# A change to a kernel

A Trainium2 kernel in raw Bass. Each change is traced through the code before it is run; then its result is given, and at the end why.

## The inputs

From the reference program:

~~~python
kernel_name = 'mk_gnn_ffn_d4_gnn_r32_be2b57'
~~~

The reference program's inputs, by name, type and shape:

~~~text
x: float32 [625, 768]
src: int32 [20000]
dst: int32 [20000]
L0_gnn_W1s: float32 [768, 768]
L0_gnn_b1s: float32 [768]
L0_gnn_W1d: float32 [768, 768]
L0_gnn_b1d: float32 [768]
L0_gnn_attn1: float32 [8, 96]
L0_gnn_ln1_w: float32 [768]
L0_gnn_ln1_b: float32 [768]
L0_gnn_Wos: float32 [768, 768]
L0_gnn_bos: float32 [768]
L0_gnn_Wod: float32 [768, 768]
L0_gnn_bod: float32 [768]
L0_gnn_attno: float32 [1, 768]
L0_gnn_lno_w: float32 [768]
L0_gnn_lno_b: float32 [768]
L0_ffn_router_w: float32 [768, 8]
L0_ffn_router_b: float32 [8]
L0_ffn_w1: float32 [8, 768, 3072]
L0_ffn_b1: float32 [8, 3072]
L0_ffn_w2: float32 [8, 3072, 768]
L0_ffn_b2: float32 [8, 768]
L1_gnn_W1: float32 [1024, 768]
L1_gnn_att_src1: float32 [8, 128]
L1_gnn_att_dst1: float32 [8, 128]
L1_gnn_b1: float32 [1024]
L1_gnn_W2: float32 [768, 1024]
L1_gnn_att_src2: float32 [1, 768]
L1_gnn_att_dst2: float32 [1, 768]
L1_gnn_b2: float32 [768]
L1_ffn_w_in: float32 [128, 768]
L1_ffn_g_in: float32 [768]
L1_ffn_w_out: float32 [768, 64]
L1_ffn_g_out: float32 [64]
L2_gnn_W: float32 [768, 768]
L2_gnn_b: float32 [768]
L2_ffn_gate_w: float32 [768, 6]
L2_ffn_gate_b: float32 [6]
L2_ffn_w1: float32 [6, 768, 96]
L2_ffn_b1: float32 [6, 96]
L2_ffn_w2: float32 [6, 96, 768]
L2_ffn_b2: float32 [6, 768]
L3_gnn_W1: float32 [768, 768]
L3_gnn_a_src1: float32 [4, 192]
L3_gnn_a_dst1: float32 [4, 192]
L3_gnn_b1: float32 [768]
L3_gnn_W2: float32 [768, 768]
L3_gnn_a_src2: float32 [4, 192]
L3_gnn_a_dst2: float32 [4, 192]
L3_gnn_b2: float32 [768]
L3_ffn_router_w: float32 [8, 768]
L3_ffn_router_b: float32 [8]
L3_ffn_expert_w: float32 [8, 768, 768]
L3_ffn_expert_b: float32 [8, 768]
~~~

## The kernel

This version passes the check below. Parts that the changes do not touch are left out, as marked.

~~~python
from contextlib import ExitStack
import numpy as np
import concourse.bass as bass
from concourse import mybir
F32 = mybir.dt.float32
BF16 = mybir.dt.bfloat16
F16 = mybir.dt.float16
F32R = mybir.dt.float32r
I32 = mybir.dt.int32
U32 = mybir.dt.uint32
ACT = mybir.ActivationFunctionType
ALU = mybir.AluOpType
AX_X = mybir.AxisListType.X
P = 128
SPLIT = 112
N = 625
R = 125
T = N // R
D = 768
KD = D // P
# ... lines 21 to 29 stand in the diff
NG = FF // (P * FC)
G1 = KD * FC * P + FC
G2 = FC * D
# ... lines 33 to 54 left out
HEADS = [
# ... lines 56 to 79 left out
def build(nc, ins, out):
    ctx = ExitStack()
    with ctx:
        def sb(name, shape, dt=F32):
            return ctx.enter_context(nc.sbuf_tensor(name, shape, dt))
        def sem(name):
            return ctx.enter_context(nc.semaphore(name))
        def wait(eng, s, value):
            if isinstance(value, int) and value <= 0:
                return
            eng.wait_ge(s, value)
        src_rows = nc.dram_tensor("src_rows", [N, GW], F32, kind="Internal").ap()
        logits8 = nc.dram_tensor("logits8", [N * N + 1, 8], F32, kind="Internal").ap()
# ... lines 93 to 98 stand in the diff
            w1s = early.enter_context(nc.sbuf_tensor("w1s", [P, 2, 2, G2], F32R))
            w2s = early.enter_context(nc.sbuf_tensor("w2s", [P, 2, 2, G2], F32R))
            hid2 = early.enter_context(nc.sbuf_tensor("hid2", [P, 2, 2, FC * TU], F32R))
# ... lines 102 to 105 left out
        WB = sb("WB", [P, 2 * 6144])
        O = sb("O", [P, T, 1024])
        F = sb("F", [P, T, 1024])
        PB = sb("PB", [P, 3840])
        X = sb("X", [R, T, D])
        XN = sb("XN", [P, T, D])
        XT = sb("XT", [P, 8, N])
        C = sb("C", [P, T, N])
        NEG = sb("NEG", [P, T, N])
        W = sb("W", [P, 4, N])
        PT = sb("PT", [P, 2, T, R])
        idx = sb("idx", [P, 2 * ES], I32)
# ... lines 118 to 124 stand in the diff
        iota8 = sb("iota8", [P, 8])
        stats = sb("stats", [R, T, 2, 6])
        mv = sb("mv", [R, T, 2])
# ... lines 128 to 139 left out
        dots = sb("dots", [P, EU, 8])
        lgr = sb("lgr", [P, EU, 8])
# ... lines 142 to 151 left out
        ones = sb("ones", [P, P])
# ... lines 153 to 155 left out
        before = sb("before", [R, R])
# ... lines 157 to 166 left out
        b1c = sb("b1c", [P, 2, FC])
        Fz = F[:, :, :].rearrange("p t c -> p (t c)")
        Oz = O[:, :, :].rearrange("p t c -> p (t c)")
# ... lines 170 to 176 stand in the diff
        source = idx[:, 0:ES]
        chunk = idx[:, ES:2 * ES]
        Wz = W[:, :, :].rearrange("p a b -> p (a b)")
        PTz = PT[:, :, :, :].rearrange("p a b c -> p (a b c)")
        ge, inb, run = [Wz[:, 400 * k:400 * k + 393].bitcast(F16)[:, 0:T * ET].rearrange("p (b t) -> p b t", b=T)
                        for k in range(3)]
        spread = Wz[:, 1200:1200 + T * ET].rearrange("p (b t) -> p b t", b=T)
        tile_of, place_in, src1, dst1 = [F[:, k, GW:GW + ET] for k in range(4)]
        qgap = [F[:, k, GW + 160:GW + 224].bitcast(F16) for k in range(2)]
        ohq = [(O if b < 15 else F)[:, b % 15 // 3 if b < 15 else 4, GW + 64 * (b % 3):GW + 64 * (b % 3) + 64].bitcast(F16)
# ... lines 187 to 198 stand in the diff
        wlin = [WB[:, 6144 * u:6144 * (u + 1)] for u in range(2)]
        TMP = W[:, :, :].rearrange("p a b -> p (a b)")[0:R, 0:1024]
        TMP2 = W[:, :, :].rearrange("p a b -> p (a b)")[0:R, 1024:2048]
        uw3 = [C[:, :, :].rearrange("p t n -> p (t n)")[:, 0:G3], NEG[:, :, :].rearrange("p t n -> p (t n)")[:, 0:G3]]
        hidT = WB[0:64, 3072:3072 + N].rearrange("p (t n) -> p t n", t=T)
# ... lines 204 to 207 left out
        uw2 = [PB[:, G2 * u:G2 * (u + 1)] for u in range(2)]
        yT = XTz[:, 0:KD * TU].rearrange("p (k n) -> p k n", k=KD)
        picked = WB[0:R, 0:2 * T * D].rearrange("p (k t d) -> p k t d", k=2, t=T)
        def mask(of=None):
            return (of or NEG)[0:R, :, :].rearrange("p t n -> p (t n)")
        def par(slot, width, w=None):
# ... lines 214 to 220 stand in the diff
        s_rowt = sem("row_counts_ready")
        s_roff = sem("row_offsets_in_psum")
        s_place = sem("edge_places_ready")
        s_qg = sem("place_gaps_ready")
        s_q = sem("place_onehots_ready")
        s_val = sem("tile_values_ready")
        s_pm = sem("edges_moved")
        s_sorted = sem("sorted_edges_ready")
# ... lines 229 to 235 stand in the diff
        s_low = sem("low_values_ready")
        s_zeroed = sem("logit_tables_zeroed")
        s_blank = sem("blank_rows_ready")
        s_zslots = sem("slot_tables_zeroed")
        s_oh = sem("onehots_ready")
        s_ohu = sem("onehots_used")
        s_cnt = sem("counts_ready")
# ... lines 243 to 255 left out
        s_line = sem("linear_evacuated")
        s_frow = sem("table_rows_ready")
        s_tab = sem("tables_written")
        s_gat = [sem(f"rows_gathered{u}") for u in range(EU)]
        s_gc = sem("source_rows_copied")
        s_ng = sem("node_gaps_ready")
        s_ohs = sem("source_onehots_ready")
        s_mul = sem("edge_products_ready")
        s_hd = sem("edge_head_sums_ready")
        s_lg = sem("edge_logits_ready")
        s_sc = sem("edge_logits_scattered")
        s_alt = [sem(f"edge_logits_in_table{k}") for k in range(2)]
# ... lines 268 to 348 left out
        block = ctx.enter_context(nc.Block())
# ... lines 350 to 367 left out
        def _(sp):
            def in_two(out, rows, sem):
                for a, b in ((0, SPLIT), (SPLIT, R)):
                    sp.dma_start(out(a, b), rows(a, b)).then_inc(sem, 16)
# ... lines 372 to 378 left out
            def fill_tables():
                sp.wait_ge(s_zero, 1)
                zeros = NEG[:, :, :].rearrange("p t n -> p (t n)")
# ... lines 382 to 385 left out
                sp.wait_ge(s_low, 1)
                for table in tables1:
# ... lines 388 to 393 stand in the diff
            def router(n):
                if n:
# ... lines 396 to 398 left out
                sp.dma_start(rb[:, 0:N_EXP[n]], ins[ROUTERS[n][1]].to_broadcast([R, N_EXP[n]])).then_inc(s_rw, 16)
                sp.dma_start(mixb[0:N_EXP[n], :], ins[MIXB[n]]).then_inc(s_rw, 16)
            sp.dma_start(idx[:, 0:2 * ET], ins["edges"].rearrange("p t k -> p (t k)")).then_inc(s_idx, 16)
            sp.dma_start(iota, ins["iota"]).then_inc(s_idx, 16)
            sp.dma_start(ident[:], ins["ident"]).then_inc(s_idx, 16)
# ... lines 404 to 408 left out
            for g in range(2):
# ... lines 410 to 415 left out
                    sp.wait_ge(s_zslots, SLOTS0)
                    linear_weights(3)
# ... lines 418 to 423 stand in the diff
                        if t >= 2:
                            sp.wait_ge(s_lm, 8 * (t - 1))
                        tile = logits8[0:N * N].rearrange("(t p n) h -> t p n h", t=T, p=R)[t]
                        in_two(lambda a, b: ltile[a:b, t % 2], lambda a, b: tile[a:b], s_lt[t % 2])
                else:
                    for k, table in enumerate(tables1):
                        sp.wait_ge(s_alt[k], 16 * ((ES + 1 - k) // 2))
# ... lines 431 to 444 left out
            def unit_loads(u):
# ... lines 446 to 449 left out
                then = sp.value_load(uexp[0:1, bass.ds(u + 1, 1)], min_val=0, max_val=7)
# ... lines 451 to 478 left out
            sp.dma_start(WB[:, 0:768], ins["L1_ffn_w_in"]).then_inc(s_bw, 16)
            sp.dma_start(WB[0:64, 768:1536], ins["L1_ffn_w_out"]).then_inc(s_bw, 16)
# ... lines 481 to 485 left out
            sp.dma_start(WB[:, 0:3456], ins["L2_ffn_w1"]).then_inc(s_m2w, 16)
            sp.dma_start(WB[0:96, 3456:3456 + 4608], ins["L2_ffn_w2"]).then_inc(s_m2w, 16)
            sp.dma_start(WB[0:96, 8064:8070], ins["L2_ffn_b1"]).then_inc(s_m2w, 16)
# ... lines 489 to 507 left out
        def _(pool):
# ... lines 509 to 536 left out
            def edges(g):
                pool.wait_ge(s_tab, 32 * T * (g + 1))
                pool.wait_ge(s_line, 4 * T * (g + 1))
                if g == 0:
                    pool.wait_ge(s_sorted, 1)
                for i in range(ES + LAG):
                    if i < ES:
                        gathers(i)
                    if g == 0 and i == LAG:
                        pool.wait_ge(s_zeroed, LOGITS0)
                    if i >= LAG:
                        scatter(i - LAG, g)
            pool.memset(NEG[:], 0.0).then_inc(s_zero, 1)
            pool.memset(C[:], NEGBIG).then_inc(s_low, 1)
# ... lines 551 to 553 left out
            pool.wait_ge(s_blank, 1)
            pool.wait_ge(s_lm, 8)
            for table, units in ((slot_rows, NU + 1), (slot_outs, NU)):
                flat = table.rearrange("(a p b) d -> a p (b d)", a=units, p=P)
                for a in range(units):
                    pool.dma_start(flat[a], blank).then_inc(s_zslots, 16)
# ... lines 560 to 582 left out
            for k in range(2):
                for t in range(T):
                    pool.indirect_dma_start(
                        out=picked[:, k, t, :], out_offset=None, in_=slot_outs,
                        in_offset=bass.IndirectOffsetOnAxis(ap=slots[:, k, t:t + 1], axis=0)).then_inc(s_yg[k], 16)
# ... lines 588 to 590 left out
        def _(pe):
            def row_offsets():
                pe.wait_ge(s_rowt, 1)
                pe.matmul(PS[:, 7, 0:T], earlier, tally[:, 0, 0:T], start=True, stop=True)
                pe.matmul(PS[:, 7, 8:8 + T], ones[:], tally[:, 0, 0:T], start=True, stop=True).then_inc(s_roff, 1)
            def move_edges(a, b):
                pe.wait_ge(s_trc, 2 * T)
                for t in range(a, min(b, ET)):
                    pe.wait_ge(s_q, t + 1)
                    pe.wait_ge(s_val, t + 1)
                    pe.matmul(PS[:, 0, 0:2 * ES], ohq[t % NB], ohv[t % NB], start=t == 0, stop=t == ET - 1)\
                      .then_inc(s_pm, 1)
            def turn_targets():
# ... lines 604 to 657 stand in the diff
                    pe.wait_ge(s_rows, T * n + t + 1)
                    for half in range(2):
                        g = 2 * T * n + 2 * t + half
                        wait(pe, s_trc, g - 3)
                        for k in range(per):
                            kk = half * per + k
                            tr = pe.transpose(PS[:, g % 4, k * R:(k + 1) * R],
                                              src[0:R, t, kk * P:(kk + 1) * P], ident[0:R, 0:R])
                        tr.then_inc(s_trp, 1)
            def linear(n, between=None):
# ... lines 668 to 671 left out
                for t in range(T):
                    pe.wait_ge(s_trc, 2 * T * m + 2 * t + 2)
                    for half in range(2):
                        g = 2 * T * n + 2 * t + half
                        wait(pe, s_line, g - 3)
                        for k in range(kc):
                            mm = pe.matmul(PS[0:R, 4 + g % 4, 0:hw], XT[:, k, t * R:(t + 1) * R],
                                           w[:, k, half * hw:(half + 1) * hw], start=(k == 0), stop=(k == kc - 1))
                        mm.then_inc(s_linp, 1)
                    if between:
                        between(t)
            def attend(n):
                h, c, kind = HEADS[n]["h"], HEADS[n]["c"], HEADS[n]["kind"]
# ... lines 685 to 691 left out
                def broadcast(head):
                    wait(pe, s_v, gat + T * head)
                    for a, b in ((0, 512), (512, N)):
                        mm = pe.matmul(PSz[0:R, a:b], ident[0:h, head:head + 1].to_broadcast([h, R]),
                                       AT[0:h].rearrange("h t n -> h (t n)")[:, a:b], start=True, stop=True)
                    mm.then_inc(s_bc, 1)
# ... lines 698 to 861 left out
            def mixture1():
# ... lines 863 to 866 left out
                for e in range(6):
                    for hf, (a, b) in enumerate(HALVES):
# ... lines 869 to 873 left out
                        mm.then_inc(s_ma, 1)
# ... lines 875 to 878 left out
            def mixture2():
                def two_experts(j):
                    for u in range(2):
                        pe.wait_ge(s_l3, j * 4 + 2 * u + 2)
                        for t in range(T):
                            d = u * T + t
                            wait(pe, s_md, MB3 + d + j * (2 * T) - 1)
                            for half in range(2):
                                for k in range(KD):
                                    for n, (a, b) in enumerate(((0, 0), (0, 1), (1, 0))):
                                        col = k % 3 * D + half * 384
                                        mm = pe.matmul(PS[:, 4 + 2 * ((MB3 + d) % 2) + half, 0:384],
# ... lines 891 to 893 left out
                            mm.then_inc(s_mb, 1)
# ... lines 895 to 898 left out
            def bit_layer():
                w1 = WB[:, 0:768].rearrange("p (k o) -> p k o", k=KD)
                pe.wait_ge(s_babs, 1)
                pe.matmul(PS[:, 4, 0:2], ones[:], ws[:, 0:2], start=True, stop=True).then_inc(s_bpe, 1)
                transpose_rows(5, O)
                pe.wait_ge(s_bwq, 1)
                for t in range(T):
                    pe.wait_ge(s_trc, 2 * T * 5 + 2 * t + 2)
                    for k in range(KD):
                        mm = pe.matmul(PS[0:R, 5 + t // 3, (t % 3) * P:(t % 3 + 1) * P],
                                       XT[:, k, t * R:(t + 1) * R], w1[:, k, :], start=(k == 0), stop=(k == KD - 1))
                mm.then_inc(s_bpe, 1)
# ... lines 911 to 915 left out
                for t in range(T):
                    wait(pe, s_badd, t - 1)
                    for half in range(2):
                        mm = pe.matmul(PS[0:R, 4 * (t % 2) + 2 + half, 0:384], hidT[:, t, :],
                                       WB[0:64, 768 + half * 384:768 + (half + 1) * 384], start=True, stop=True)
                    mm.then_inc(s_bout, 1)
            pe.wait_ge(s_idx, 48)
            row_offsets()
            transpose_rows(0, XN)
            linear(0, lambda t: move_edges(NB * (t - 1), NB * t) if t else None)
# ... lines 926 to 938 stand in the diff
            route(0, 2)
            mix_bias(0)
# ... lines 941 to 970 left out
        def _(act):
# ... lines 972 to 979 left out
            def place_onehots(a, b):
# ... lines 981 to 987 left out
                for t in range(a, b):
                    if t + 1 < ET:
                        place_gap(t + 1)
# ... lines 991 to 1016 stand in the diff
            def attend(n):
                h, kind = HEADS[n]["h"], HEADS[n]["kind"]
                soft = units_before(n, ("table", "gat"))
                every = units_before(n, ("table", "gat", "average"))
                gats = sum(s["kind"] == "gat" for s in HEADS[:n])
                heads = sum(s["h"] for s in HEADS[:n] if s["kind"] == "gat")
# ... lines 1023 to 1028 left out
                for s in range(units + 2):
                    if kind == "gat" and s < units:
# ... lines 1031 to 1033 left out
                        act.activation(W[0:R, s % 4, :], PSz[0:R, 0:N], ACT.Identity,
                                       bias=a_d[:, t, head:head + 1]).then_inc(s_v, 1)
                    if kind != "average" and 1 <= s <= units:
                        v = s - 1
                        act.wait_ge(s_lm, soft + v + 1)
                        act.activation(W[0:R, v % 4, :], W[0:R, v % 4, :], ACT.Exp, bias=nmx[:, v % 4:v % 4 + 1],
                                       accum_out=den[:, v % 4:v % 4 + 1]).then_inc(s_e, 1)
# ... lines 1041 to 1047 left out
            def elu_exp(g):
                for t in range(T):
                    act.wait_ge(s_neg, T * g + t + 1)
                    act.activation(F[0:R, t, 0:D], F[0:R, t, 0:D], ACT.Exp).then_inc(s_elu, 1)
            def route(n):
# ... lines 1053 to 1055 left out
                for t in range(T):
                    a = act.activation(comb2[:, t, 0:e], LG[:, t, 0:e], ACT.Exp, bias=gate[:, 2, t:t + 1],
                                       accum_out=gate[:, 3, t:t + 1])
# ... lines 1059 to 1063 left out
            def mixture0():
                def round_rows(u):
                    for b in range(KD // 2):
                        act.wait_ge(s_ut, u * (KD // 2) + b + 1)
                        act.copy(urowsT2[:, 0, 2 * b * TU:2 * (b + 1) * TU], PS[:, b % 2, 0:2 * TU]).then_inc(s_uc, 1)
                def round_first(u, g):
                    act.wait_ge(s_w1[g % 2], u * (16 * NG // 2) + 16 * (g // 2 + 1))
                    wait(act, s_ua, u * (NG * FC) + (g - 1) * FC)
                    act.copy(w1s[:, g % 2, 0, :], uw1[g % 2][:, 0:G1 - FC]).then_inc(s_hi1, 1)
                def round_second(u, g):
                    act.wait_ge(s_w2[g % 2], u * (16 * NG // 2) + 16 * (g // 2 + 1))
                    wait(act, s_ub, u * NG + g - 1)
                    act.copy(w2s[:, g % 2, 0, :], uw2[g % 2]).then_inc(s_hi2, 1)
# ... lines 1077 to 1120 left out
            def mixture1():
                hT = Oz[0:96, 0:2 * N].rearrange("p (u n) -> p u n", u=2)
                act.wait_ge(s_m2w, 48)
                for e in range(6):
                    wait(act, s_mb, T * (e - 1))
                    for hf, (a, b) in enumerate(HALVES):
                        q = 2 * e + hf
                        act.wait_ge(s_ma, q + 1)
                        act.activation(hT[:, e % 2, a:b], PS[0:96, q % 4, 0:b - a], ACT.Gelu,
                                       bias=WB[0:96, 8064 + e:8065 + e]).then_inc(s_mg, 1)
            def mixture2():
                def round_expert(e, u):
                    wait(act, s_mb, MB3 + (e - 1) * T)
                    for half in range(2):
                        act.wait_ge(s_m3w[half], e * 16 + 16)
                        act.copy(w3s[:, 2 * u + half, 0, :], uw3[half]).then_inc(s_h3, 1)
                act.wait_ge(s_sec, 7)
                act.wait_ge(s_trc, 2 * T * 11)
                act.copy(XT2[:, 0, :, 0:N], XT[:, 0:KD, :]).then_inc(s_xh, 1)
                for e in range(2):
                    for half in range(2):
                        act.wait_ge(s_m3w[half], e * 16 + 16)
                        act.copy(w3s[:, 2 * e + half, 0, :], uw3[half]).then_inc(s_h3, 1)
# ... lines 1144 to 1148 left out
            def bit_layer():
# ... lines 1150 to 1154 left out
                for t in range(T):
                    act.wait_ge(s_by, t + 1)
                    act.activation(F[0:R, t, 0:D], O[0:R, t, 0:D], ACT.Abs).then_inc(s_bya, 1)
                transpose_rows(5)
                act.wait_ge(s_bh, 1)
                act.activation(F[0:R, 0:T, 0:64], O[0:R, 0:T, 192:256], ACT.Silu).then_inc(s_bsil, 1)
                act.wait_ge(s_by2, 1)
                act.activation(F[0:R, 0:T, 512:576], O[0:R, 0:T, 64:128], ACT.Abs).then_inc(s_bya, 1)
                act.wait_ge(s_bpe, 3)
                act.copy(hidT, PSz[0:64, 0:T * P].rearrange("h (t n) -> h t n", t=T)[:, :, 0:R]).then_inc(s_bqt, 1)
# ... lines 1165 to 1175 stand in the diff
            route(0)
            mix_bias(0)
            mixture0()
# ... lines 1179 to 1199 left out
        def _(dve):
            linked = [0]
            def link(ins):
                linked[0] += 1
                ins.then_inc(s_link, 1)
                dve.wait_ge(s_link, linked[0])
# ... lines 1206 to 1208 left out
            def rows(t, buf, width=D):
# ... lines 1210 to 1237 left out
            def rank_edges():
# ... lines 1239 to 1258 left out
                units, end, start, base = [tally[:, k, 0:T] for k in range(1, 5)]
# ... lines 1260 to 1291 left out
            def edge_values(a, b):
                for t in range(a, min(b, ET)):
# ... lines 1294 to 1296 left out
                    dve.tensor_scalar(ohv[t % NB][:, ES:2 * ES], iota16[:, 0:ES], tile_of[:, t:t + 1],
                                      src1[:, t:t + 1], ALU.is_equal, ALU.mult).then_inc(s_val, 1)
            def sorted_edges():
# ... lines 1300 to 1303 left out
                dve.tensor_scalar(pad, idf[:, 1, :], 0.0, float(N * N + N + 1), ALU.is_lt, ALU.mult)
                dve.tensor_scalar(inside, idf[:, 0, :], 0.0, None, ALU.max)
                link(dve.scalar_tensor_tensor(out=keyf, in0=idf[:, 1, :], scalar=float(N), in1=idf[:, 0, :],
                                              op0=ALU.mult, op1=ALU.add))
                dve.tensor_copy(source, inside)
                link(dve.tensor_tensor(keyf, keyf, pad, ALU.add))
                dve.tensor_copy(key[:], keyf)
# ... lines 1311 to 1329 stand in the diff
            def mask_end(n):
                off = (Oz if n else XTz)[0:R, 0:T * N]
                link(dve.tensor_scalar(off, mask(C), 0.5, NEGBIG, ALU.is_lt, ALU.mult))
                dve.wait_ge(s_ln, n + 1)
                link(dve.tensor_tensor(mask(), mask(), off, ALU.add))
            def edge_rows(n, g, side, between=None):
                buf = (F, O)[side]
                for t in range(T):
                    for half in range(2):
                        q = 2 * T * n + 2 * t + half
                        dve.wait_ge(s_linp, q + 1)
                        dve.tensor_tensor(buf[0:R, t, half * 384:(half + 1) * 384], PS[0:R, 4 + q % 4, 0:384],
                                          PB[0:R, side * D + half * 384:side * D + (half + 1) * 384], ALU.add)\
                           .then_inc(s_line, 1)
                    if g:
                        link(dve.memset(buf[0:R, t, D:GW], 0.0))
                    dve.wait_ge(s_line, q + 1)
                    link(dve.scalar_tensor_tensor(out=TMP[:, 0:D], in0=rows(t, buf), scalar=0.2,
                                                  in1=par(2, D), op0=ALU.mult, op1=ALU.mult))
                    h = HEADS[g]["h"]
                    dve.tensor_reduce(buf[0:R, t, D:D + h], TMP[:, 0:D].rearrange("p (h c) -> p h c", h=h),
# ... lines 1351 to 1408 stand in the diff
                gat = units_before(n, ("gat",))
                every = units_before(n, ("table", "gat", "average"))
# ... lines 1411 to 1437 left out
                def evacuate(s):
                    head, t = place(s)
                    dve.wait_ge(s_op, every + s + 1)
                    if kind == "average":
                        scale = dinv[:, t:t + 1]
                    else:
                        dve.wait_ge(s_p, soft + s + 1)
                        scale = rden[:, s % 8:s % 8 + 1]
# ... lines 1446 to 1456 left out
                    else:
                        dve.tensor_scalar(o, i, scale, None, ALU.mult).then_inc(s_out, 1)
# ... lines 1459 to 1466 left out
            def elu(g):
                for t in range(T):
                    dve.tensor_scalar(rows(t, F), rows(t, O), 0.0, None, ALU.min).then_inc(s_neg, 1)
# ... lines 1470 to 1729 left out
            def bit_layer():
# ... lines 1731 to 1779 left out
                for t in range(T):
                    ins = dve.tensor_tensor_reduce(out=O[0:R, t, 64:128], in0=O[0:R, t, 0:64], in1=O[0:R, t, 0:64],
                                                   scale=1.0, scalar=0.0, op0=ALU.mult, op1=ALU.add,
                                                   accum_out=bs[0:R, 7, t:t + 1])
# ... lines 1784 to 1793 left out
                for t in range(T):
                    dve.wait_ge(s_bout, t + 1)
                    bank = 4 * (t % 2) + 2
# ... lines 1797 to 1811 left out
            for g in range(2):
                params(g)
                if g == 0:
# ... lines 1815 to 1826 stand in the diff
                if g == 0:
                    dve.wait_ge(s_rows, 2 * T)
# ... lines 1829 to 1861 left out
            dve.tensor_reduce(degv[:], C[0:R], AX_X, ALU.add).then_inc(s_var, 1)
# ... lines 1863 to 1956 left out
~~~

## The check

Each version is built for the chip and then run in the instruction-level simulator with its race detector on. The run must end, and the outputs must be finite and agree with the reference within bounds. A version can fail by a data race, a semaphore race, a deadlock, NaN or inf, wrong values, a read of memory that it has not written, or a refusal by the build. The simulator fills memory that was never written with NaN and refuses most reads of bytes that still belong to an earlier tile.

## Change 1, to the kernel above

~~~diff
--- before.py
+++ after.py
@@ -21,9 +21,10 @@
 E = 20000
 ET = -(-E // P)
 EU = 8
+CH = 16
+HA = 392
 ES = (E + T * (P - 1)) // P
 NB = 16
-NC = 8
 GW = D + 8
 FF = 3072
 FC = 2
@@ -93,6 +94,7 @@
         logits1 = nc.dram_tensor("logits1", [N * N + 1, 1], F32, kind="Internal").ap()
         other1 = nc.dram_tensor("other1", [N * N + 1, 1], F32, kind="Internal").ap()
         tables1 = [logits1, other1]
+        targets = nc.dram_tensor("targets", [ES, P], F16, kind="Internal").ap()
         slot_rows = nc.dram_tensor("slot_rows", [(NU + 1) * TU, D], F32, kind="Internal").ap()
         slot_outs = nc.dram_tensor("slot_outs", [NU * TU, D], F32, kind="Internal").ap()
         with ExitStack() as early:
@@ -118,7 +120,7 @@
         key = sb("key", [P, ES], I32)
         idf = sb("idf", [P, 2, ES])
         node = sb("node", [P, 1])
-        idT = sb("idT", [P, 2, P])
+        idT = sb("idT", [P, 2, P], F16)
         tally = sb("tally", [P, 6, 8])
         ident = sb("ident", [P, P])
         AT = sb("AT", [8, T, R])
@@ -170,7 +172,7 @@
         XTz = XT[:, :, :].rearrange("p k n -> p (k n)")
         iota = XTz[:, 6 * N:7 * N]
         iota16 = XTz[:, 7 * N:7 * N + (N + 1) // 2].bitcast(F16)
-        gap = XTz[:, 0:(N + 1) // 2].bitcast(BF16)
+        sgap = XTz[:, 0:(N + 1) // 2].bitcast(BF16)
         earlier = XTz[:, 4688:4688 + P]
         chunkf = XTz[:, 4688 + P:4688 + P + ES]
         given = idx[:, 0:2 * ET].rearrange("p (t k) -> p t k", k=2)
@@ -187,12 +189,14 @@
                for b in range(NB)]
         ohv = [(Wz[:, 1024 + ES * b:1024 + ES * (b + 1)] if b < 9 else PTz[:, ES * (b - 9):ES * (b - 8)]).bitcast(F16)
                for b in range(NB)]
-        oht = [O[:, k // 2, GW + 64 * (k % 2):GW + 64 * (k % 2) + 63].bitcast(BF16) for k in range(NC)]
-        ohs = [(Wz[:, 320 * k:320 * k + 313] if k < 6 else PTz[:, 320 * (k - 6):320 * (k - 6) + 313]).bitcast(BF16)
-               for k in range(NC)]
+        oht = [O[:, k, GW:GW + 63].bitcast(BF16) for k in range(4)]
+        ohs = [Wz[:, 320 * k:320 * k + (N + 1) // 2].bitcast(BF16) for k in range(4)]
+        tails = [F[:, k, GW + 232:GW + 240] for k in range(4)]
         gs = [WB[:, u * GW:(u + 1) * GW] for u in range(EU)]
         attx = WB[:, EU * GW:(EU + 1) * GW]
         ohT = [WB[0:R, (EU + 1) * GW + P * b:(EU + 1) * GW + P * (b + 1)] for b in range(2)]
+        spread_ids = [WB[:, (EU + 1) * GW + 2 * P + 1024 * b:(EU + 1) * GW + 2 * P + 1024 * (b + 1)].bitcast(F16)
+                      for b in range(2)]
         ltile = WB[0:R, 0:10000].rearrange("p (u n h) -> p u n h", u=2, h=8)
         ltile1 = WB[0:R, 0:2 * T * N].rearrange("p (k t n) -> p k t n", k=2, t=T)
         blank = WB[:, 10752:12288]
@@ -214,7 +218,10 @@
             return PB[0:R, slot * width:slot * width + (w or width)]
         PS = ctx.enter_context(nc.psum_tensor("PS", [P, 8, 512], F32))
         PSz = PS[:, :, :].rearrange("p b n -> p (b n)")
-        zw = [PS[:, 2 * b:2 * b + 2, 0:GW // 2] for b in range(3)]
+        zw = [PS[:, 2 * b:2 * b + 2, 0:GW // 2] for b in range(4)]
+        zA = PS[:, 6, P - 15:P - 15 + HA]
+        zB = PS[:, 7, 0:GW - HA]
+        rest = PSz[0:R, 5 * 512:5 * 512 + T * P].rearrange("p (c n) -> p c n", c=T)[:, :, 0:N - 512]
         s_const = sem("consts_loaded")
         s_x = sem("x_loaded")
         s_idx = sem("edges_loaded")
@@ -229,7 +236,12 @@
         s_idt = sem("targets_turned")
         s_idc = sem("targets_copied")
         s_seed = sem("sum_banks_opened")
-        s_tb = sem("targets_broadcast")
+        s_idw = sem("turned_targets_stored")
+        s_idb = [sem(f"target_spread{b}_loaded") for b in range(2)]
+        s_rem = sem("rest_of_counts_added")
+        s_ca = sem("first_columns_copied")
+        s_za = sem("first_columns_added")
+        s_wa = sem("first_columns_weighed")
         s_tt = sem("turned_onehots_ready")
         s_zp = sem("target_rows_added")
         s_zero = sem("zeros_ready")
@@ -388,6 +400,17 @@
                     flat1 = table[0:N * N].rearrange("(p b) h -> p (b h)", p=R)
                     for a, b in ((0, SPLIT), (SPLIT, R)):
                         sp.dma_start(flat1[a:b], C[a:b].rearrange("p t n -> p (t n)")).then_inc(s_zeroed, 16)
+            def spread_targets(g):
+                chunks = -(-ES // CH)
+                sp.wait_ge(s_frow, 2 * T * (g + 1))
+                for c in range(chunks):
+                    q = g * chunks + c
+                    if c >= 2:
+                        sp.wait_ge(s_tt, ES * g + CH * (c - 1))
+                    a, b = CH * c, min(CH * (c + 1), ES)
+                    sp.dma_start(spread_ids[q % 2][:, 0:(b - a) * P],
+                                 targets[a:b].rearrange("(o t) p -> o (t p)", o=1).to_broadcast([P, (b - a) * P]))\
+                      .then_inc(s_idb[q % 2], 16)
             def linear_weights(n):
                 k, width, _ = LINEARS[n]
                 sp.dma_start(wlin[n % 2][:, 0:k * width], ins[LIN_W[n]]).then_inc(s_wl[n % 2], 16)
@@ -418,6 +441,12 @@
                 for t in range(T):
                     sp.wait_ge(s_frow, T * 2 * g + t + 1)
                     in_two(lambda a, b: src_rows[t * R + a:t * R + b, :], lambda a, b: F[a:b, t, 0:GW], s_tab)
+                if g == 0:
+                    sp.wait_ge(s_idc, 1)
+                    sp.dma_start(targets[0:P], idT[:, 0, :]).then_inc(s_idw, 16)
+                    sp.dma_start(targets[P:ES], idT[0:ES - P, 1, :]).then_inc(s_idw, 16)
+                    sp.wait_ge(s_idw, 32)
+                spread_targets(g)
                 if g == 0:
                     sp.wait_ge(s_sc, 16 * ES)
                     for t in range(T):
@@ -604,54 +633,56 @@
                 pe.wait_ge(s_sorted, 1)
                 pe.transpose(PS[:, 1, 0:P], idf[:, 1, 0:P], ident[:])
                 pe.transpose(PS[0:ES - P, 1, P:2 * P], idf[:, 1, P:ES], ident[:]).then_inc(s_idt, 1)
-            def count_edges():
+            def block(i):
+                return pe.value_load(chunk[0:1, i:i + 1], min_val=0, max_val=T - 1)
+            def first_edges():
                 pe.wait_ge(s_line, 2 * T * 2)
                 pe.wait_ge(s_zero, 1)
-                for bank in (2, 3, 4, 5, 6, 0, 1):
+                for bank in (2, 3, 4, 5, 6, 7, 0, 1):
                     if bank == 1:
                         pe.wait_ge(s_idc, 1)
-                    pe.matmul(PS[0:R, bank, 0:500], NEG[:, 0, 0:R], iota[:, 0:500], start=True, stop=False,
-                              skip_group_check=True)
-                def block(i):
-                    return pe.value_load(chunk[0:1, i:i + 1], min_val=0, max_val=T - 1)
+                    mm = pe.matmul(PS[:, bank, :], NEG[:, 0, 0:P], iota[:, 0:512], start=True, stop=False,
+                                   skip_group_check=True)
+                mm.then_inc(s_seed, 1)
+                pe.wait_ge(s_frow, 2 * T)
                 c, then = block(0), block(1)
                 for i in range(ES):
+                    wait(pe, s_wa, i)
                     pe.wait_ge(s_oh, i + 1)
-                    if i % 4 == 3:
-                        pe.wait_ge(s_ohs, i // 4 + 1)
-                    for out, a, b in ((PS[0:R, 0:T, 0:500], 0, 500),
-                                      (PSz[0:R, T * 512:T * 512 + T * P].rearrange("p (c n) -> p c n", c=T)[:, :, 0:R], 500, N)):
-                        mm = pe.matmul(out[:, bass.ds(c, 1), :].rearrange("p o n -> p (o n)"), oht[i % NC][:, 0:R],
-                                       ohs[i % NC][:, a:b], start=False, stop=i == ES - 1, skip_group_check=True)
-                    mm.then_inc(s_ohu, 1)
+                    if i % 2:
+                        pe.wait_ge(s_ohs, i // 2 + 1)
+                    pe.matmul(rest[:, bass.ds(c, 1), :].rearrange("p o n -> p (o n)"), oht[i % 4][:, 0:R],
+                              ohs[i % 4][:, 512:N], start=False, stop=i == ES - 1, skip_group_check=True)\
+                      .then_inc(s_rem, 1)
+                    pe.matmul(PS[0:R, bass.ds(c, 1), :].rearrange("p o n -> p (o n)"), oht[i % 4][:, 0:R],
+                              ohs[i % 4][:, 0:512], start=False, stop=i == ES - 1, skip_group_check=True)\
+                      .then_inc(s_ohu, 1)
+                    pe.wait_ge(s_tt, i + 1)
+                    pe.wait_ge(s_ca, i + 1)
+                    pe.matmul(zA, ohT[i % 2], O[0:R, bass.ds(c, 1), 0:HA].rearrange("p o n -> p (o n)"),
+                              start=False, stop=True, skip_group_check=True).then_inc(s_za, 1)
+                    pe.wait_ge(s_gc, i + 1)
+                    pe.matmul(zB, ohT[i % 2], O[0:R, bass.ds(c, 1), HA:GW].rearrange("p o n -> p (o n)"),
+                              start=False, stop=True, skip_group_check=True).then_inc(s_zp, 1)
                     c, then = then, block(i + 2) if i + 2 < ES else None
                 pe.wait_ge(s_cnt, 1)
-            def add_targets(g):
-                base = ES * g
-                def broadcast(i):
-                    rows = min(P, ES - i // P * P)
-                    wait(pe, s_tt, base + i - 1)
-                    pe.matmul(PS[0:R, 6 + i % 2, 0:P], ident[0:rows, i % P:i % P + 1].to_broadcast([rows, R]),
-                              idT[0:rows, i // P, :], start=True, stop=True).then_inc(s_tb, 1)
-                pe.wait_ge(s_line, 2 * T * (2 * g + 2))
-                for bank in range(6):
+            def second_edges():
+                pe.wait_ge(s_line, 2 * T * 4)
+                for bank in range(8):
                     mm = pe.matmul(PS[:, bank, 0:GW // 2], ones[:], iota[:, 0:GW // 2], start=True, stop=False,
                                    skip_group_check=True)
                 mm.then_inc(s_seed, 1)
-                broadcast(0)
-                broadcast(1)
-                pe.wait_ge(s_frow, T * (2 * g + 2))
+                pe.wait_ge(s_frow, 4 * T)
+                c, then = block(0), block(1)
                 for i in range(ES):
-                    c = pe.value_load(chunk[0:1, i:i + 1], min_val=0, max_val=T - 1)
-                    pe.wait_ge(s_tt, base + i + 1)
-                    pe.wait_ge(s_gc, base + i + 1)
+                    pe.wait_ge(s_tt, ES + i + 1)
+                    pe.wait_ge(s_gc, ES + i + 1)
                     for half in range(2):
-                        mm = pe.matmul(zw[i % 3][:, half, :], ohT[i % 2],
+                        mm = pe.matmul(zw[i % 4][:, half, :], ohT[i % 2],
                                        O[0:R, bass.ds(c, 1), half * (GW // 2):(half + 1) * (GW // 2)]
                                        .rearrange("p o n -> p (o n)"), start=False, stop=True, skip_group_check=True)
                     mm.then_inc(s_zp, 1)
-                    if i + 2 < ES:
-                        broadcast(i + 2)
+                    c, then = then, block(i + 2) if i + 2 < ES else None
             def transpose_rows(n, src):
                 per = TR_CHUNKS[n] // 2
                 for t in range(T):
@@ -926,13 +957,12 @@
             linear(1, lambda t: move_edges(NB * (T + t - 1), NB * (T + t)))
             move_edges(NB * (2 * T - 1), ET)
             turn_targets()
-            count_edges()
-            add_targets(0)
+            first_edges()
             attend(0)
             transpose_rows(1, XN)
             linear(2)
             linear(3)
-            add_targets(1)
+            second_edges()
             attend(1)
             pe.wait_ge(s_const, 48)
             transpose_rows(2, XN)
@@ -991,26 +1021,44 @@
                     act.wait_ge(s_qg, t + 1)
                     wait(act, s_pm, t - NB + 1)
                     act.activation(ohq[t % NB], qgap[t % 2], ACT.Relu, bias=ones[:, 0:1], scale=-1.0).then_inc(s_q, 1)
-            def source_onehots():
+            def turned_targets():
                 act.wait_ge(s_idt, 1)
                 act.copy(idT[:, 0, :], PS[:, 1, 0:P])
                 act.copy(idT[0:ES - P, 1, :], PS[0:ES - P, 1, P:2 * P]).then_inc(s_idc, 1)
-                act.wait_ge(s_line, 2 * T * 2)
-                for k, i in enumerate(range(3, ES, 4)):
-                    wait(act, s_ohs, k)
-                    act.activation(gap, iota16, ACT.Abs, bias=idf[:, 0, i:i + 1], scale=-1.0).then_inc(s_ng, 1)
-                    act.wait_ge(s_ng, k + 1)
-                    wait(act, s_ohu, i - NC + 1)
-                    act.activation(ohs[i % NC], gap, ACT.Relu, bias=ones[:, 0:1], scale=-1.0).then_inc(s_ohs, 1)
-            def edges(g):
-                act.wait_ge(s_seed, g + 1)
+            def source_gap(i):
+                act.activation(sgap, iota16, ACT.Abs, bias=idf[:, 0, i:i + 1], scale=-1.0).then_inc(s_ng, 1)
+            def source_onehot(i):
+                act.wait_ge(s_ng, i // 2 + 1)
+                wait(act, s_ohu, i - 3)
+                act.activation(ohs[i % 4], sgap, ACT.Relu, bias=ones[:, 0:1], scale=-1.0).then_inc(s_ohs, 1)
+            def first_edges():
+                act.wait_ge(s_frow, 2 * T)
+                for i in (1, 3):
+                    wait(act, s_ohs, i // 2)
+                    source_gap(i)
+                    source_onehot(i)
+                act.wait_ge(s_seed, 1)
                 for i in range(ES):
                     u = i % EU
-                    act.wait_ge(s_gat[u], 16 * (g * ((ES - u + EU - 1) // EU) + i // EU + 1))
-                    wait(act, s_lg, ES * g + i - 2 if i > 2 else 0)
-                    act.copy(zw[i % 3], gs[u].rearrange("p (a c) -> p a c", a=2)).then_inc(s_gc, 1)
-                    if g == 0 and i == 24:
-                        log_counts(0)
+                    act.wait_ge(s_gat[u], 16 * (i // EU + 1))
+                    act.wait_ge(s_rem, i + 1)
+                    act.copy(zA, gs[u][:, 0:HA]).then_inc(s_ca, 1)
+                    j = i + 5 - i % 2
+                    if j < ES:
+                        if i % 2 == 0:
+                            wait(act, s_ohs, j // 2)
+                            source_gap(j)
+                        else:
+                            source_onehot(j)
+                    wait(act, s_mul, i)
+                    act.copy(zB, gs[u][:, HA:GW]).then_inc(s_gc, 1)
+            def second_edges():
+                act.wait_ge(s_seed, 2)
+                for i in range(ES):
+                    u = i % EU
+                    act.wait_ge(s_gat[u], 16 * ((ES - u + EU - 1) // EU + i // EU + 1))
+                    act.wait_ge(s_lg, ES + max(i - 3, 0))
+                    act.copy(zw[i % 4], gs[u].rearrange("p (a c) -> p a c", a=2)).then_inc(s_gc, 1)
             def log_counts(n):
                 act.wait_ge(s_many, n + 1)
                 act.activation(mask(), mask(), ACT.Ln).then_inc(s_ln, 1)
@@ -1165,11 +1213,14 @@
             place_onehots(0, NB)
             transpose_rows(0)
             place_onehots(NB, ET)
-            source_onehots()
+            turned_targets()
             for g in range(2):
                 if g:
                     transpose_rows(1)
-                edges(g)
+                    second_edges()
+                else:
+                    first_edges()
+                    log_counts(0)
                 attend(g)
                 elu_exp(g)
             transpose_rows(2)
@@ -1311,19 +1362,17 @@
                 dve.scalar_tensor_tensor(out=idf[:, 1, :], in0=chunkf, scalar=-float(R), in1=idf[:, 1, :],
                                          op0=ALU.mult, op1=ALU.add).then_inc(s_sorted, 1)
                 dve.wait_ge(s_sorted, 1)
-            def count_onehots():
-                for i in range(ES):
-                    wait(dve, s_ohu, i - NC + 1)
-                    ins = dve.tensor_scalar(oht[i % NC][:, 0:R], iota16[:, 0:R], idf[:, 1, i:i + 1], None, ALU.is_equal)
-                    if i % 4 != 3:
-                        ins = dve.tensor_scalar(ohs[i % NC], iota16, idf[:, 0, i:i + 1], None, ALU.is_equal)
-                    ins.then_inc(s_oh, 1)
+            def count_onehots(i):
+                wait(dve, s_ohu, i - 3)
+                ins = dve.tensor_scalar(oht[i % 4][:, 0:R], iota16[:, 0:R], idf[:, 1, i:i + 1], None, ALU.is_equal)
+                if i % 2 == 0:
+                    ins = dve.tensor_scalar(ohs[i % 4], iota16, idf[:, 0, i:i + 1], None, ALU.is_equal)
+                ins.then_inc(s_oh, 1)
             def counts_out():
                 dve.wait_ge(s_ohu, ES)
                 dve.wait_ge(s_zeroed, LOGITS0)
-                dve.tensor_copy(C[0:R, :, 0:500], PS[0:R, 0:T, 0:500])
-                dve.tensor_copy(C[0:R, :, 500:N], PSz[0:R, T * 512:T * 512 + T * P]
-                                .rearrange("p (c n) -> p c n", c=T)[:, :, 0:R]).then_inc(s_cnt, 1)
+                dve.tensor_copy(C[0:R, :, 0:512], PS[0:R, 0:T, :])
+                dve.tensor_copy(C[0:R, :, 512:N], rest).then_inc(s_cnt, 1)
                 dve.wait_ge(s_cnt, 1)
             def mask_start():
                 dve.tensor_scalar(mask(), mask(C), 1.0, None, ALU.max).then_inc(s_many, 1)
@@ -1351,58 +1400,85 @@
                                       AX_X, ALU.add).then_inc(s_frow, 1)
                     if between:
                         between(t)
-            def edges(g):
-                base = ES * g
-                h = HEADS[g]["h"]
-                def halves(ap):
-                    return ap.rearrange("p (a c) -> p a c", a=2)
-                def turned_onehot(i):
-                    dve.wait_ge(s_tb, base + i + 1)
-                    wait(dve, s_zp, base + i - 1)
-                    dve.tensor_scalar(ohT[i % 2], PS[0:R, 6 + i % 2, 0:P], node[0:R], None, ALU.is_equal)\
-                       .then_inc(s_tt, 1)
-                def weigh(i, u):
-                    dve.wait_ge(s_zp, base + i + 1)
-                    if g == 0:
-                        dve.scalar_tensor_tensor(out=halves(gs[u]), in0=zw[i % 3], scalar=0.0, in1=halves(attx),
-                                                 op0=ALU.max, op1=ALU.mult).then_inc(s_mul, 1)
-                    else:
-                        dve.scalar_tensor_tensor(out=halves(gs[u]), in0=zw[i % 3], scalar=0.0, in1=halves(attx),
-                                                 op0=ALU.max, op1=ALU.mult, accum_out=dots[:, u, 0:1])\
-                           .then_inc(s_hd, 1)
-                def head_sums(i, u):
+            def turned_onehot(g, i):
+                chunks = -(-ES // CH)
+                q = g * chunks + i // CH
+                if i % CH == 0:
+                    dve.wait_ge(s_idb[q % 2], 16 * (q // 2 + 1))
+                wait(dve, s_zp, ES * g + i - 1)
+                dve.tensor_scalar(ohT[i % 2], spread_ids[q % 2][0:R, i % CH * P:(i % CH + 1) * P], node[0:R], None,
+                                  ALU.is_equal).then_inc(s_tt, 1)
+            def first_edges():
+                def weigh_first(i):
+                    dve.wait_ge(s_za, i + 1)
+                    u = i % EU
+                    dve.scalar_tensor_tensor(out=gs[u][:, 0:HA], in0=zA, scalar=0.0, in1=attx[:, 0:HA],
+                                             op0=ALU.max, op1=ALU.mult).then_inc(s_wa, 1)
+                def weigh_last(i):
+                    dve.wait_ge(s_zp, i + 1)
+                    u = i % EU
+                    dve.tensor_copy(tails[i % 4], zB[:, D - HA:GW - HA])
+                    dve.scalar_tensor_tensor(out=gs[u][:, HA:GW], in0=zB, scalar=0.0, in1=attx[:, HA:GW],
+                                             op0=ALU.max, op1=ALU.mult).then_inc(s_mul, 1)
+                def head_sums(i):
+                    u = i % EU
                     dve.wait_ge(s_mul, i + 1)
                     dve.tensor_reduce(dots[:, u, :], gs[u][:, 0:D].rearrange("p (h c) -> p h c", h=8), AX_X, ALU.add)\
                        .then_inc(s_hd, 1)
                 def finish(i):
                     u = i % EU
-                    dve.wait_ge(s_hd, base + i + 1)
-                    if g == 0:
-                        wait(dve, s_sc, 16 * (i - 7))
-                    else:
-                        wait(dve, s_alt[u % 2], 16 * (i // 2 - 3))
-                    dve.scalar_tensor_tensor(out=lgr[:, u, 0:h], in0=dots[:, u, 0:h], scalar=0.8,
-                                             in1=zw[i % 3][:, 1, D - GW // 2:D - GW // 2 + h],
+                    dve.wait_ge(s_hd, i + 1)
+                    wait(dve, s_sc, 16 * (i - 7))
+                    dve.scalar_tensor_tensor(out=lgr[:, u, :], in0=dots[:, u, :], scalar=0.8, in1=tails[i % 4],
                                              op0=ALU.mult, op1=ALU.add).then_inc(s_lg, 1)
                 dve.memset(attx[:, D:GW], 0.0)
                 link(dve.tensor_copy(attx[:, 0:D], PB[:, 2 * D:3 * D]))
-                turned_onehot(0)
-                turned_onehot(1)
+                for i in range(2):
+                    count_onehots(i)
+                    turned_onehot(0, i)
                 for i in range(ES):
-                    weigh(i, i % EU)
+                    weigh_first(i)
+                    if i:
+                        head_sums(i - 1)
                     if i + 2 < ES:
-                        turned_onehot(i + 2)
-                    if g == 0:
-                        head_sums(i, i % EU)
+                        count_onehots(i + 2)
+                    weigh_last(i)
+                    if i + 2 < ES:
+                        turned_onehot(0, i + 2)
                     if i:
                         finish(i - 1)
-                    if g == 0 and i == 16:
-                        mask_start()
-                    if g == 0 and i == 40:
-                        mask_end(0)
+                head_sums(ES - 1)
                 finish(ES - 1)
-                if g == 0:
-                    dve.memset(blank, 0.0).then_inc(s_blank, 1)
+                counts_out()
+                mask_start()
+                dve.memset(blank, 0.0).then_inc(s_blank, 1)
+                mask_end(0)
+            def second_edges():
+                def halves(ap):
+                    return ap.rearrange("p (a c) -> p a c", a=2)
+                def weigh(i):
+                    u = i % EU
+                    dve.wait_ge(s_zp, ES + i + 1)
+                    dve.scalar_tensor_tensor(out=halves(gs[u]), in0=zw[i % 4], scalar=0.0, in1=halves(attx),
+                                             op0=ALU.max, op1=ALU.mult, accum_out=dots[:, u, 0:1]).then_inc(s_hd, 1)
+                def finish(i):
+                    u = i % EU
+                    dve.wait_ge(s_hd, ES + i + 1)
+                    wait(dve, s_alt[u % 2], 16 * (i // 2 - 3))
+                    dve.scalar_tensor_tensor(out=lgr[:, u, 0:1], in0=dots[:, u, 0:1], scalar=0.8,
+                                             in1=zw[i % 4][:, 1, D - GW // 2:D - GW // 2 + 1],
+                                             op0=ALU.mult, op1=ALU.add).then_inc(s_lg, 1)
+                dve.memset(attx[:, D:GW], 0.0)
+                link(dve.tensor_copy(attx[:, 0:D], PB[:, 2 * D:3 * D]))
+                turned_onehot(1, 0)
+                turned_onehot(1, 1)
+                for i in range(ES):
+                    weigh(i)
+                    if i + 2 < ES:
+                        turned_onehot(1, i + 2)
+                    if i:
+                        finish(i - 1)
+                finish(ES - 1)
             def attend(n, onto_x=False):
                 h, c, kind = HEADS[n]["h"], HEADS[n]["c"], HEADS[n]["kind"]
                 soft = units_before(n, ("table", "gat"))
@@ -1815,12 +1891,12 @@
                     edge_rows(0, 0, 0, lambda t: edge_values(NB * t, NB * (t + 1)))
                     edge_rows(1, 0, 1, lambda t: edge_values(NB * (T + t), NB * (T + t + 1)))
                     sorted_edges()
-                    count_onehots()
-                    counts_out()
                 else:
                     edge_rows(2, g, 0)
                     edge_rows(3, g, 1)
-                edges(g)
+                    second_edges()
+                if g == 0:
+                    first_edges()
                 attend(g)
                 elu(g)
                 layer_norm(1 + g, O, XN if g == 0 else O, tr=1 if g == 0 else None, w=par(3, D), b=par(4, D))
~~~

### Trace

1. Hunks in order.
 - Constants: `CH = 16`, `HA = 392` in, `NC` out.
 - DRAM `targets` [ES, P] F16.
 - `idT` becomes F16.
 - `gap` is renamed `sgap`.
 - `oht` and `ohs` go to 4 slots; `tails` in F; `spread_ids` in WB.
 - PSUM views: `zw` over 4 bank pairs, `zA` in bank 6, `zB` in bank 7, `rest` in banks 5 and 6.
 - Semaphores: `s_tb` out; `s_idw`, `s_idb`, `s_rem`, `s_ca`, `s_za`, `s_wa` in.
 - SP: `spread_targets` and the store of `idT`.
 - PE: `first_edges` joins counting and edge sums; `second_edges`.
 - ACT: `turned_targets`, `first_edges`, `second_edges`; `log_counts(0)` moves.
 - DVE: the same split, with counts and masks after the first edges.

2. Sizes. ES = 20635 // 128 = 161, giving 11 chunks of 16, the last holding one edge. `zA` is bank 6 columns 113:505. `rest` starts at 2560 with 128 per tile: c = 0..3 fill bank 5, and c = 4 starts at 3072, which is bank 6 columns 0:113. It touches `zA` without overlap, but shares its bank, so engines must be kept apart there (step 4). `zB` is 384 wide, and its tail 376:384 is 8 wide, matching `tails`.

3. SBUF overlays. `spread_ids` are WB 7240:8264 and 8264:9288, clear of `ohT` (6984:7240) and `blank` (10752 up). They lie in `wlin[1]`; could PE still read the weights? `sp.wait_ge(s_frow, 2 * T * (g + 1))` follows evacuation of linear 1 (or 3), so no. `ltile` covers them later, after `s_sc` reaches 16*161, hence after every DVE read. `tails` are F columns 1008:1016; `qgap` ends at 1000 and `tile_of` at 933. `ohs[3]` is Wz 960:1273, over `ohv[0]` and `ohv[1]`; ACT writes it after `s_idt`, which PE emits after all of `move_edges`. `TMP` has its last read before `s_frow` 10, for which ACT waits. `oht` slots overlie `ohq`, dead once the moves end; DVE has passed `sorted_edges`.

4. Bank 6 by hand. Edge 0: PE `rest`, then `s_rem` = 1; ACT waits `s_rem` 1, copies `zA`, `s_ca` = 1; PE waits it, adds, `s_za` = 1; DVE weighs, `s_wa` = 1. Edge 1: PE does `wait(pe, s_wa, i)` with 1 before touching `rest`. So even when c = 4, PE, ACT and DVE visit bank 6 in turn. Edges 80 and 160 behave identically. The Trainium skill warns that any two engines on one bank and quadrant collide, and this chain rules that out.

5. Bank 7: ACT copies `zB` after `wait(act, s_mul, i)`, PE adds after `s_gc` i+1, and DVE reads twice after `s_zp` i+1. `s_mul` rides on the second DVE read; the first is ahead of it in DVE's strict FIFO. DVE reads bank 7 only while PE is at `rest` or at banks 0..4, or waiting.

6. Written-bits. Every bank, now with 7, gets a `start=True` zero matmul over 128 partitions and 512 columns, with `NEG` still zero because `mask_start` runs after `counts_out`. The bits are set, so `rest` adds onto zero and `zA`, `zB` add onto ACT's data. The seeds wait `s_line` 20 for banks 4..7, `s_sorted` for bank 0 and `s_idc` for bank 1. No later `start=True` occurs inside the loop.

7. Onehot slots. ACT makes odd edges: 1 and 3 first, then i=0 gap for 5 and i=1 onehot for 5; i=154 and 155 make 159; i=156 would need 161 and is skipped. Gap 5 waits `s_ohs` 2, which onehots 1 and 3 give. Onehot 5 waits `s_ng` 3 and `s_ohu` 2, so edge 1's slot reader is done. Does PE give `s_ohu` 2 before it needs ACT's `s_gc` 2? Yes: the count matmuls precede the `s_ca` and `s_gc` waits. DVE's even edges wait `s_ohu` i-3, the reader of edge i-4.

8. Deadlock. DVE trip i: `weigh_first(i)` needs `s_tt` i+1, issued two trips earlier; `weigh_last(i)` needs ACT's `zB` copy, which needs `s_mul` i, from trip i-1. `finish(i-1)` needs `s_hd` i, from `head_sums(i-1)` in the same trip. Pool needs gather i before scatter i-LAG; `finish(i)` comes at trip i+1, as before. `s_hd` arrives one trip later; the waits that guard the reuse of the gather slots are in left-out lines, but 8 slots leave room. SP writes `src_rows` before `spread_targets`, so the first gathers do not hang on the spread. Nothing circular.

9. Spread counters. Chunk c ≥ 2 waits `s_tt` ES*g+16(c-1), all readers of chunk c-2. Group 0: buffer 0 takes q = 0,2..10, buffer 1 takes 1..9. Group 1 begins with q = 11 on buffer 1, expecting 16*6 after five earlier loads: correct; q = 12 expects 16*7 after six. Two loads of one buffer never fly together, since DVE has awaited the first. The DRAM read follows `s_idw` 32, both stores full, so the later DMA sees landed data. The rows are 128 + 33 = 161, all written.

10. Values. Target places are small integers, and pads, if -1 less 125 times a tile, stay below 2048 in magnitude, so exact in F16. `ohT` compares F16 with F32 `node` into F32. Tail columns: `attx[D:GW]` is zero, and `tails` saves the untouched sums before `finish`. RAW on `tails` is covered by the `s_mul` and `s_hd` waits between.

11. `second_edges`: seeds wait `s_line` 40, covering banks 4..7 now that `zw[3]` uses 6 and 7. `iota` at XTz 3750 survives six-chunk transposes and `off` (0:3125). ACT waits `s_lg` ES+i-3, the finish of edge i-4, before reusing its pair; DVE reaches that at trip i-3. Edges 0 to 3 wait only ES. `s_seed` 2 is reached.

12. End of group 0: `counts_out` waits `s_ohu` 161 and reads `rest` and banks 0..4; PE then waits `s_cnt`. `mask_start` gives `s_many`, ACT's `log_counts(0)` follows its loop, and `mask_end` waits `s_ln`. `off` overlays `sgap`, whose last reader fed `s_ohu`. `blank` is signalled before `mask_end`; Pool waits it. Whether unseen lines still name `NC`, `gap` or `s_tb` cannot be checked.

13. Weighing: no fault found. The riskiest new access is `rest` with c = 4 sharing bank 6 with `zA`; `wait(pe, s_wa, i)` together with `act.wait_ge(s_rem, i + 1)` closes it. The forecast is a pass, with doubt left for register or builder limits in unseen parts.

Verdict before the run: it passes the check (chance of passing: 82 in 100).

### Result

The version passed the check. It also gave the right result on a Trainium2 chip.

## Why change 1 passed

A near version failed with a data race:

~~~text
RaceCondition: Single-core race (core 0)
WRITE(WB) without proper synchronization with prior op READ(WB) which is PE instruction #1457, but this WRITE is only synchronized with PE instructions through #1453. The current op is SDMA packets on HWDGE queue of SP (qSPDynamicHW) engines 0,1,2,3,4,5,6,7,8,9,10,11,12,13,14,15 (#85 on engine 0).
Prior Instruction I-14069 :  PE Matmult out=[dt.float32@PS_set+3072:[[4096, 125], [1, 384]]] in=[dt.float32@WB_set+8448:[[12288, 128], [1, 384]], dt.float32@XT_set+1875:[[5000, 128], [1, 125]]] start_tensor_calc=False stop_tensor_calc=False tile_size=(128, 128) tile_position=(0, 0) 
[cut]
~~~

From that version to this one:

~~~diff
--- before.py
+++ after.py
@@ -403,4 +403,5 @@
             def spread_targets(g):
                 chunks = -(-ES // CH)
+                sp.wait_ge(s_frow, 2 * T * (g + 1))
                 for c in range(chunks):
                     q = g * chunks + c
~~~

The easiest break is in WB. `spread_ids` occupies columns 7240:9288, inside `wlin[1]` (6144 up), which holds the weights of linears 1 and 3. The line that keeps it right is `sp.wait_ge(s_frow, 2 * T * (g + 1))`. DVE raises `s_frow` only after waiting `s_linp` for both halves of each tile, so counts 10 and 20 mean that linear 1 and linear 3 have read all their weights.

The near version lacks only that wait. Its message names a read at WB 8448, which is 6144 + 3*768: k = 3, first half, tile 0 (XT offset 3*625 = 1875). The 384 columns read lie in buffer 1, 8264:9288. The write is a DMA on SP's queue.

The pair is likely linear 3 against q = 11, the first load of group 1, which goes to buffer 1. For g = 1 and c < 2 no `s_tt` wait applies, and the row stores reach only `s_frow` 15, which covers linear 2. In group 0, `sp.wait_ge(s_idc, 1)` already follows linear 1. The message does not name the group. The rule, from code and message: a DMA into reused SBUF needs a wait that covers the last PE read.

The trace in hindsight. The forecast was right. Step 3 decided it: it asked whether PE could still read `wlin[1]` and closed that with the `s_frow` wait, for linear 3 as well. Step 13 ranked bank 6 as riskiest; the near run broke in WB.

Step 5 is false in "DVE reads bank 7 only while PE is at `rest` or at banks 0..4, or waiting". PE can also run the `zA` add of edge i+1 in bank 6 then, since ACT's next `zA` copy does not wait for `s_mul` i+1. The banks differ, so it is harmless.

Step 8 rested on left-out gather waits, and step 12 left old names in unseen lines open; the run settles both.

To carry over. When a DMA target is laid over a weight buffer, check for every group that the issuing queue waits on a count raised after the last matmul that reads those weights, including the first loads, which skip the slot-reuse wait.
